# A change to a kernel

A Trainium2 kernel in Tile for eight cores. Each change is traced through the code before it is run; then its result is given, and at the end why.

## The inputs

From the reference program:

~~~python
kernel_name = 'mk_metaformer_d1_conv_nchw2048_r4_c02cf1'
_drawn_inputs = setup_float32
def setup_float32(seed: int=0):
    np.random.seed(seed)
    _w = jnp.asarray
    def _rec_inputs():
        import jax
        import jax.numpy as jnp
        _gk = jax.random.key(0)
        x = -0.0002221 + 1 * jax.random.normal(jax.random.fold_in(_gk, 1), (16, 512, 24, 8), jnp.float32)
        return x
    x = _rec_inputs()
    def _L0_conv_setup():
        import jax, jax.numpy as jnp
        from jax import lax
        import numpy as np
        B, C, H, W = (16, 512, 24, 8)
        CR = C // 8
        key = jax.random.key(0)
        k1, k2, k3, k4 = jax.random.split(key, 4)
        x = jax.random.normal(k1, (B, C, H, W), dtype=jnp.float32)
        fc1_w = jax.random.normal(k2, (CR, C), dtype=jnp.float32) * (1.0 / np.sqrt(C))
        fc2_w = jax.random.normal(k3, (C, CR), dtype=jnp.float32) * (1.0 / np.sqrt(CR))
        sa_w = jax.random.normal(k4, (1, 2, 7, 7), dtype=jnp.float32) * 0.1
        return {'x': x, 'fc1_w': fc1_w, 'fc2_w': fc2_w, 'sa_w': sa_w}
    _L0_conv_all = _L0_conv_setup()
    _L0_conv_in = {k: v for k, v in _L0_conv_all.items() if k in ('fc1_w', 'fc2_w', 'sa_w')}
    del _L0_conv_all
    def _L0_ffn_setup():
        import jax, jax.numpy as jnp
        import numpy as np
        EPS = 1e-05
        def _bitlinear(x, w):
            rms = jax.lax.rsqrt(jnp.maximum(jnp.mean(w * w), EPS))
            w_quant = jnp.clip(jnp.round(w * rms), -1.0, 1.0) / rms
            w_quant = jax.lax.stop_gradient(w_quant - w) + w
            scale = 127.0 / jnp.maximum(jnp.max(jnp.abs(x), axis=-1, keepdims=True), EPS)
            x_quant = jnp.clip(jnp.round(x * scale), -128.0, 127.0) / scale
            x_quant = jax.lax.stop_gradient(x_quant - x) + x
            return jnp.einsum('bsd,fd->bsf', x_quant, w_quant)
        key = jax.random.key(0)
        k1, k2, k3 = jax.random.split(key, 3)
        n_embd, d_ff = (512, 2048)
        B, S = (4, 512)
        x = jax.random.normal(k1, (B, S, n_embd), dtype=jnp.float32)
        w1 = jax.random.normal(k2, (d_ff, n_embd), dtype=jnp.float32) * 0.02
        w2 = jax.random.normal(k3, (n_embd, d_ff), dtype=jnp.float32) * 0.02
        return {'x': x, 'w1': w1, 'w2': w2}
    _L0_ffn_all = _L0_ffn_setup()
    _L0_ffn_in = {k: v for k, v in _L0_ffn_all.items() if k in ('w1', 'w2')}
    del _L0_ffn_all
    return {'x': x, 'L0_conv_fc1_w': _L0_conv_in['fc1_w'], 'L0_conv_fc2_w': _L0_conv_in['fc2_w'], 'L0_conv_sa_w': _L0_conv_in['sa_w'], 'L0_ffn_w1': _L0_ffn_in['w1'], 'L0_ffn_w2': _L0_ffn_in['w2']}
def setup_float32(seed=0):
    import zlib
    import numpy as np
    out = dict(_drawn_inputs(seed))
    spreads = {}
    factors = {}
    for name, (base, spread) in spreads.items():
        noise = np.random.default_rng([zlib.crc32(name.encode()), seed]).standard_normal(out[name].shape)
        drawn = base * np.exp(spread * noise) if base else spread * noise
        out[name] = jnp.asarray(drawn.astype(out[name].dtype))
    for name, factor in factors.items():
        out[name] = (out[name] * factor).astype(out[name].dtype)
    return out
def setup_inputs():
    return {k: jnp.asarray(v).astype(jnp.bfloat16) for k, v in setup_float32(0).items()}
~~~

## The kernel

This version passes the check below.

~~~python
import concourse.bass as bass
from concourse import mybir
from concourse.libnrt import (
    PhysicalAddress,
    get_dma_mask_from_physical,
    logical_to_physical_core_id,
)
from concourse.masks import make_identity
F32 = mybir.dt.float32
BF = mybir.dt.bfloat16
FP16 = mybir.dt.float16
ALU = mybir.AluOpType
ACT = mybir.ActivationFunctionType
AX = mybir.AxisListType
MAGIC = 1536.0
MESH = ("core_a", "core_b", "hbm")
PIECES = {0: [(0, 0, 128), (1, 0, 64)], 1: [(1, 64, 128), (2, 0, 128)]}
def input_shard_spec():
    return {
        "x": (MESH, None, None, None),
        "L0_ffn_w1": (MESH, None),
        "L0_ffn_w2": (None, MESH),
    }
def kernel(tc, ins, outs):
    nc = tc.nc
    x, fc1, fc2, saw = ins["x"], ins["L0_conv_fc1_w"], ins["L0_conv_fc2_w"], ins["L0_conv_sa_w"]
    w1, w2 = ins["L0_ffn_w1"], ins["L0_ffn_w2"]
    out = outs[0]
    V, S, T, G, SY = nc.vector, nc.scalar, nc.tensor, nc.gpsimd, nc.sync
    ET = mybir.EngineType
    with (
        tc.sbuf_pool(name="const", bufs=1) as cp,
        tc.tile_pool(name="dram", bufs=1, space=bass.MemoryType.DRAM) as dp,
        tc.psum_pool(name="ps", bufs=1) as pp,
    ):
        def psA(shape, dt, name):
            return pp.tile(shape, dt, tag="A", bufs=4, name=name)
        def psT(shape, dt, name):
            return pp.tile(shape, dt, tag="T", bufs=2, name=name)
        def psM(shape, dt, name):
            return pp.tile(shape, dt, tag="M", bufs=2, name=name)
        def sb(shape, dt, name):
            return cp.tile(shape, dt, name=name, tag=name, bufs=1)
        sumall = [sb([1, 8, 2], F32, f"sumall{k}") for k in range(2)]
        w1all = [sb([128, 8, 4, 128], BF, f"w1all{i}") for i in range(2)]
        w2all = sb([128, 8, 2, 512], BF, "w2all")
        gath = [[sb([128, 4, 384], BF, f"gath{k}{d}") for d in range(2)] for k in range(4)]
        xs = sb([128, 2, 4, 192], BF, "xs")
        xv = x.rearrange("b (p j) h w -> p b j (h w)", j=4)
        w1r = sb([128, 2, 512], BF, "w1r")
        w2r = sb([128, 4, 256], BF, "w2r")
        fc1r = sb([64, 512], BF, "fc1r")
        fc2r = sb([128, 4, 64], BF, "fc2r")
        pad = sb([94, 15], BF, "pad")
        V.memset(pad[:], 0.0)
        for ch in range(2):
            (SY if ch else S).dma_start(out=pad[ch * 47 + 20:ch * 47 + 27, 4:11], in_=saw[0, ch])
        SY.dma_start(out=xs[:, 0], in_=xv[:, 0])
        SY.dma_start(out=xs[:, 1], in_=xv[:, 1])
        SY.dma_start(out=w1r[:], in_=w1.rearrange("(i p) c -> p i c", i=2))
        SY.dma_start(out=fc1r[:], in_=fc1[:, :])
        SY.dma_start(out=fc2r[:], in_=fc2.rearrange("(p j) r -> p j r", j=4))
        cc_cm = tc.collective(
            replica_groups=[list(range(8))],
            shared_outs=[*[t[:] for t in sumall], *[t[:] for t in w1all], w2all[:], *[g[:] for p in gath for g in p]], sems=13)
        cc = cc_cm.__enter__()
        ms_cm = tc.manual_schedule(engines={ET.PE, ET.DVE, ET.Activation, ET.Pool})
        ms_cm.__enter__()
        warm = sb([128, 1], F32, "warm")
        V.memset(warm[:], 0.0)
        S.activation(warm[:], warm[:], ACT.Gelu)
        idb = sb([128, 128], BF, "idb")
        make_identity(nc, idb[:])
        ones = sb([128, 128], F32, "ones")
        V.memset(ones[:], 1.0)
        nhalf = sb([128, 1], F32, "nhalf")
        V.memset(nhalf[:], -0.5)
        eps2 = sb([128, 1], F32, "eps2")
        V.memset(eps2[:], 1e-5)
        phalf = sb([128, 1], F32, "phalf")
        V.memset(phalf[:], 0.5)
        idh = sb([128, 128], FP16, "idh")
        make_identity(nc, idh[:])
        idf = sb([128, 128], F32, "idf")
        G.tensor_copy(idf[:], idb[:])
        rev = sb([96, 96], BF, "rev")
        G.memset(rev[:], 0.0)
        G.affine_select(out=rev[:], in_=rev[:], compare_op=ALU.not_equal, fill=1.0,
                        base=-95, pattern=[[1, 96]], channel_multiplier=1)
        sel = sb([128, 3, 2], BF, "sel")
        V.memset(sel[:], 0.0)
        V.memset(sel[:, 0, 0:1], 1.0)
        V.memset(sel[0:64, 1, 0:1], 1.0)
        V.memset(sel[64:128, 1, 1:2], 1.0)
        V.memset(sel[:, 2, 1:2], 1.0)
        NP = 47 * 15
        pd = dp.tile([94, 15], BF, name="pd")
        S.dma_start(out=pd[:], in_=pad[:])
        S.dma_start(out=w2r[:], in_=w2.rearrange("(p j) f -> p j f", j=4))
        traw = []
        for hf in range(2):
            t = sb([96, 2, 360], BF, f"thalf{hf}")
            for ch in range(2):
                src = pd[0:1, 0:1]
                src = bass.AP(tensor=src.tensor, offset=src.offset + ch * NP + hf * 12 * 15,
                              ap=[[15, 12], [1, 8], [1, 353]])
                SY.dma_start(out=t[:, ch, 0:353], in_=src)
            traw.append(t)
        xt = [sb([128, 512], BF, f"xt{c}") for c in range(3)]
        xn = [sb([128, 512], BF, f"xn{c}") for c in range(3)]
        px, stt, mv, rs1 = {}, {}, {}, {}
        pT = [pp.tile([128, 2, 384], BF, tag="A", bufs=4, name=f"xnT{h}") for h in range(2)]
        def x_transposes(c, psl, v):
            if c not in px:
                px[c] = (psA if c == 2 else psT)([128, 512], BF, "xp")
            for j in range(4):
                T.transpose(px[c][psl, j * 128:(j + 1) * 128], v[:, j, :], idb[:])
        def ln1_bn(c):
            st = stt[c] = sb([128, 6], F32, f"st{c}")
            V.bn_stats(st[:], px[c][:])
            if c < 2:
                S.copy(xt[c][:], px[c][:])
        def ln1_stats(c, mid=None):
            st = stt[c]
            m = mv[c] = sb([128, 2], F32, f"mv{c}")
            V.bn_aggr(m[:], st[:])
            if mid:
                mid()
            V.tensor_scalar(out=m[:, 1:2], in0=m[:, 1:2], scalar1=1e-6, scalar2=None, op0=ALU.add)
            rs1[c] = sb([128, 1], F32, f"rs{c}")
            G.tensor_tensor(out=rs1[c][:], in0=m[:, 1:2], in1=nhalf[:], op=ALU.pow)
        def ln1_apply(c):
            V.tensor_scalar(out=xn[c][:], in0=(px if c == 2 else xt)[c][:], scalar1=mv[c][:, 0:1], scalar2=rs1[c][:],
                            op0=ALU.subtract, op1=ALU.mult)
        def ln1_transposes(c):
            for j in range(4):
                T.transpose(pT[j // 2][:, j % 2, c * 128:(c + 1) * 128], xn[c][:, j * 128:(j + 1) * 128], idb[:])
        ssum = sb([128, 2], F32, "ssum")
        mysum = sb([1, 2, 2], F32, "mysum")
        def sumsq(k, w):
            junk = sb([128, 1024], BF, f"sqw{k}")
            S.activation(junk[:], w, ACT.Square, accum_out=ssum[:, k:k + 1])
        def send_sum(k):
            pm = psM([1, 2], F32, "pm_sum")
            for n in range(2):
                T.matmul(pm[:, n:n + 1], lhsT=ones[:, 0:1], rhs=ssum[:, k:k + 1], start=True, stop=True)
            return pm
        def send_sum2(k, pm):
            (S.copy if k else V.tensor_copy)(mysum[:, k, :], pm[:])
            inc = cc.remote_dma_broadcast_einops(sumall[k][:], mysum[:, k, :], remote_sem=cc.sems[k],
                                                 repeat="R p f -> S p R f")
            cc.wait_inc(cc.sems[k], inc, acquire=[sumall[k][:]])
        th = [sb([128, 1], F32, f"th{k}") for k in range(2)]
        th2 = [sb([128, 1], F32, f"th2{k}") for k in range(2)]
        def threshold(k):
            pm = psM([128, 16], F32, "pm_bc")
            T.matmul(pm[:], lhsT=ones[0:1, :], rhs=sumall[k][:].rearrange("o r k -> o (r k)"), start=True, stop=True)
            return pm
        ggs = [sb([128, 1], F32, f"gg{k}") for k in range(2)]
        def threshold2(k, pm, step):
            gg = ggs[k]
            if step == 0:
                V.tensor_reduce(gg[:], pm[:], axis=AX.X, op=ALU.add)
                return
            V.tensor_scalar(out=gg[:], in0=gg[:], scalar1=0.125 / (2048 * 512), scalar2=0.25e-5, op0=ALU.mult, op1=ALU.max)
            G.tensor_tensor(out=th[k][:], in0=gg[:], in1=phalf[:], op=ALU.pow)
        def rms_scale(k):
            G.tensor_scalar(out=th2[k][:], in0=th[k][:], scalar1=2.0 if k else 2.0 / 512.0, scalar2=0.0, op0=ALU.mult, op1=ALU.add)
        def ternary(k, wt, allt, sem, name, E, mid=None, fill=lambda n: None):
            sh = [128, 4, wt.shape[-1]] if k == 0 else list(wt.shape)
            pos = sb(sh, BF, f"wpos{name}")
            neg = sb(sh, BF, f"wneg{name}")
            q = sb(sh, BF, f"wq{name}")
            fill(0)
            E.tensor_scalar(out=pos[:], in0=wt, scalar1=th[k][:], scalar2=None, op0=ALU.is_gt)
            fill(1)
            E.tensor_scalar(out=neg[:], in0=wt, scalar1=-1.0, scalar2=th[k][:], op0=ALU.mult, op1=ALU.is_gt)
            fill(2)
            if mid:
                mid()
            E.tensor_tensor(out=q[:], in0=pos[:], in1=neg[:], op=ALU.subtract)
            fl = allt[:].rearrange("p r a b -> p r (a b)")
            inc = cc.remote_dma_broadcast_einops(fl, q[:].rearrange("p a b -> p (a b)"),
                                                 remote_sem=sem, repeat="R p f -> S p R f")
            cc.wait_inc(sem, inc, acquire=[allt[:]])
        thalf = []
        def conv_compact():
            for hf in range(2):
                tcmp = sb([96, 2, 24, 8], BF, f"tcmp{hf}")
                G.tensor_copy(tcmp[:], traw[hf][:].rearrange("p c (h w) -> p c h w", w=15)[:, :, :, 0:8])
                thalf.append(tcmp[:].rearrange("p c h w -> p c (h w)"))
        tz = {}
        TZ = {"A": (0, 0, 0, 128, 0), "B": (0, 0, 128, 64, 0), "C": (1, 64, 0, 64, 64), "D": (1, 0, 64, 128, 64)}
        for name in "ABCD":
            tz[name] = sb([128, 2, 256], BF, f"tz{name}")
            V.memset(tz[name][:, :, 192 * (1 - TZ[name][0]):192 * (1 - TZ[name][0]) + 64], 0.0)
        def toeplitz(name):
            b, prow, t0, nt, c0 = TZ[name]
            pt = psT([128, 2, 192], BF, "tzp")
            for ch in range(2):
                for hf in range(2):
                    T.matmul(
                        pt[prow:prow + nt, ch, 96 * (1 - hf):96 * (1 - hf) + 96],
                        lhsT=thalf[hf][:, ch, t0:t0 + nt], rhs=rev[:], is_transpose=True)
            S.copy(tz[name][prow:prow + nt, :, c0:c0 + 192], pt[prow:prow + nt, :, :])
        x1 = [sb([128, 512], BF, f"x1_{c}") for c in range(3)]
        xsum = [sb([128, 1], F32, f"xsum{c}") for c in range(3)]
        yy = [sb([128, 512], BF, f"yy_{c}") for c in range(3)]
        xnT = sb([128, 4, 384], BF, "xnT")
        pool = [sb([128, 4, 2], BF, f"pool{b}") for b in range(2)]
        hs = [sb([64, 1], BF, f"hs{b}") for b in range(2)]
        tca = [sb([128, 512], BF, f"tca{b}") for b in range(2)]
        cak2 = [sb([128, 4], BF, f"cak2{b}") for b in range(2)]
        ssb = [sb([128, 2, 2], BF, f"ssb{b}") for b in range(2)]
        tg = [sb([128, 2], F32, f"tg{b}") for b in range(2)]
        pca = {}
        def at_avg(b):
            pv = psM([128, 4], F32, "pm_avg")
            cs = [c for c, _, _ in PIECES[b]]
            for j in range(4):
                for n, c in enumerate(cs):
                    T.matmul(pv[:, j:j + 1], lhsT=xn[c][:, j * 128:(j + 1) * 128], rhs=sel[:, c, b:b + 1],
                             start=(n == 0), stop=(n == len(cs) - 1))
            S.mul(pool[b][:, :, 0], pv[:], 1.0 / 192.0)
        def at_xnT(b):
            bs = slice(b * 192, (b + 1) * 192)
            for h in range(2):
                S.copy(xnT[:, 2 * h:2 * h + 2, bs], pT[h][:, :, bs])
        fold = sb([128, 4, 168], BF, "fold")
        def at_max_fold(b, step):
            o = b * 192
            if step == 0:
                V.tensor_tensor(out=fold[:, :, 0:96], in0=xnT[:, :, o:o + 96], in1=xnT[:, :, o + 96:o + 192], op=ALU.max)
            elif step == 1:
                V.tensor_tensor(out=fold[:, :, 96:144], in0=fold[:, :, 0:48], in1=fold[:, :, 48:96], op=ALU.max)
            elif step == 2:
                V.tensor_tensor(out=fold[:, :, 144:168], in0=fold[:, :, 96:120], in1=fold[:, :, 120:144], op=ALU.max)
            else:
                V.tensor_reduce(pool[b][:, :, 1], fold[:, :, 144:168], axis=AX.X, op=ALU.max)
        def at_max(b, h):
            bs = slice(b * 192, (b + 1) * 192)
            V.tensor_reduce(pool[b][:, 2 * h:2 * h + 2, 1], pT[h][:, :, bs], axis=AX.X, op=ALU.max)
        def at_fc1(b):
            ph = psM([64, 2], F32, "pm_h")
            for j in range(4):
                T.matmul(ph[:], lhsT=fc1T[:, j, :], rhs=pool[b][:, j, :], start=(j == 0), stop=(j == 3))
            return ph
        def at_relu(b, ph):
            hr = sb([64, 2], F32, f"hr{b}")
            V.tensor_scalar(out=hr[:], in0=ph[:], scalar1=0.0, scalar2=0.0, op0=ALU.max, op1=ALU.add, accum_out=hs[b][:])
        def at_fc2(b):
            pc = pca[b] = psA([128, 512], F32, "pca")
            T.matmul(pc[:], lhsT=hs[b][:].to_broadcast([64, 128]), rhs=fc2T[:], start=True, stop=True)
            pk = psM([128, 4], F32, "pm_col")
            for j in range(4):
                T.matmul(pk[:, j:j + 1], lhsT=fc2T[:, j * 128:(j + 1) * 128], rhs=hs[b][:], start=True, stop=True)
            S.activation(tca[b][:], pc[:], ACT.Tanh, scale=0.5)
            cak = sb([128, 4], F32, f"cak{b}")
            S.activation(cak[:], pk[:], ACT.Tanh, scale=0.5)
            return cak
        def at_gain(b, cak):
            V.tensor_scalar(out=tca[b][:], in0=tca[b][:], scalar1=1.0, scalar2=None, op0=ALU.add)
            V.tensor_scalar(out=cak2[b][:], in0=cak[:], scalar1=0.5 / 512, scalar2=0.5 / 512, op0=ALU.mult, op1=ALU.add)
        def at_mean(b):
            psv = psM([128, 2], F32, "pm_sv")
            if b == 0:
                cols = [(0, 0, 128), (1, 128, 192)]
            else:
                cols = [(0, 128, 256), (1, 256, 384)]
            for n, k0, k1_ in cols:
                for j in range(4):
                    T.matmul(psv[0:k1_ - k0, n:n + 1], lhsT=xnT[:, j, k0:k1_], rhs=cak2[b][:, j:j + 1], start=(j == 0), stop=(j == 3))
            for n, k0, k1_ in cols:
                S.copy(ssb[b][0:k1_ - k0, 0, n:n + 1], psv[0:k1_ - k0, n:n + 1])
        def at_y(b):
            for n, (c, p0, p1) in enumerate(PIECES[b]):
                V.tensor_tensor_reduce(out=yy[c][p0:p1, :], in0=tca[b][p0:p1, :], in1=xn[c][p0:p1, :], scale=0.5,
                                       scalar=-3.0e38, op0=ALU.mult, op1=ALU.max,
                                       accum_out=ssb[b][p0:p1, 1, n:n + 1])
        def at_conv(b, n):
            pg = psM([128, 1], F32, "pm_g")
            k = 0
            for ch in range(2):
                for pn, (tn, (c, p0, p1)) in enumerate(zip("AB" if b == 0 else "CD", PIECES[b])):
                    T.matmul(pg[:], lhsT=tz[tn][p0:p1, ch, n * 128:(n + 1) * 128],
                             rhs=ssb[b][p0:p1, ch, pn:pn + 1], start=(k == 0), stop=(k == 3))
                    k += 1
            S.activation(tg[b][:, n:n + 1], pg[:], ACT.Tanh, scale=0.5)
        def at_gate(b, n):
            V.tensor_scalar(out=tg[b][:, n:n + 1], in0=tg[b][:, n:n + 1], scalar1=0.5, scalar2=0.5, op0=ALU.mult, op1=ALU.add)
        def at_out(b, n):
            c, p0, p1 = PIECES[b][n]
            V.scalar_tensor_tensor(out=x1[c][p0:p1, :], in0=yy[c][p0:p1, :], scalar=tg[b][p0:p1, n:n + 1],
                                   in1=xt[c][p0:p1, :], op0=ALU.mult, op1=ALU.add, accum_out=xsum[c][p0:p1, :])
        w1v = [w[:].rearrange("p r j f -> p j r f") for w in w1all]
        q1T = [sb([128, 4, 128], BF, f"q1T{c}") for c in range(3)]
        q2T = [sb([128, 16, 128], BF, f"q2T{c}") for c in range(3)]
        k1 = [sb([128, 1], F32, f"k1{c}") for c in range(3)]
        hm = [sb([128, 8], F32, f"hm{c}") for c in range(3)]
        hmj = [sb([128, 4], F32, f"hmj{c}") for c in range(3)]
        k1a = [sb([128, 1], F32, f"k1a{c}") for c in range(3)]
        hh = [sb([128, 2048], BF, f"h{c}") for c in range(3)]
        def norm2(c, fill=lambda n: None):
            xc = sb([128, 512], BF, f"xc{c}")
            fill(0)
            V.tensor_scalar(out=xc[:], in0=x1[c][:], scalar1=512.0, scalar2=xsum[c][:], op0=ALU.mult, op1=ALU.subtract)
            fill(1)
            am = sb([128, 4], F32, f"am{c}")
            V.tensor_reduce(am[:, 0:1], xc[:], axis=AX.X, op=ALU.max, apply_absolute_value=True)
            fill(2)
            V.tensor_scalar(out=am[:, 1:2], in0=am[:, 0:1], scalar1=512.0 * 1e-5 * (1e-5 ** 0.5), scalar2=1.0 / 127.0,
                            op0=ALU.max, op1=ALU.mult)
            fill(3)
            V.reciprocal(am[:, 2:3], am[:, 1:2])
            q1 = sb([128, 512], FP16, f"q1{c}")
            V.tensor_scalar(out=q1[:], in0=xc[:], scalar1=am[:, 2:3], scalar2=MAGIC, op0=ALU.mult, op1=ALU.add)
            return q1, am, xc
        vsum = [sb([128, 2], F32, f"vs{c}") for c in range(3)]
        def norm2_sq(c, xc):
            sqc = sb([128, 512], BF, f"sqc{c}")
            S.activation(sqc[:], xc[:], ACT.Square, scale=1.0 / 512.0, accum_out=vsum[c][:, 0:1])
            S.activation(vsum[c][:, 1:2], vsum[c][:, 0:1], ACT.Identity, scale=1.0 / 512.0, bias=eps2[:])
        def norm2_rs(c, am):
            vs = vsum[c]
            G.tensor_tensor(out=k1a[c][:], in0=am[:, 1:2], in1=th2[0][:], op=ALU.mult)
            rs = sb([128, 1], F32, f"rs2{c}")
            G.tensor_tensor(out=rs[:], in0=vs[:, 1:2], in1=nhalf[:], op=ALU.pow)
            return rs
        def fc1_transposes():
            pt = psT([128, 4, 64], BF, "fc1p")
            for j in range(4):
                T.transpose(pt[:, j, :], fc1r[:, j:512:4], idb[0:64, 0:64])
            S.copy(fc1T[:], pt[:])
        def fc2_transposes():
            pt = psT([64, 512], BF, "fc2p")
            for j in range(4):
                T.transpose(pt[:, j * 128:(j + 1) * 128], fc2r[:, j, :], idb[:])
            S.copy(fc2T[:], pt[:])
        fc1T = sb([128, 4, 64], BF, "fc1T")
        fc2T = sb([64, 512], BF, "fc2T")
        w1t = sb([128, 4, 256], BF, "w1t")
        w2t = sb([128, 2, 512], BF, "w2t")
        def w1_transposes():
            pt = psT([128, 4, 256], BF, "w1p")
            for j in range(4):
                for i in range(2):
                    T.transpose(pt[:, j, i * 128:(i + 1) * 128], w1r[:, i, j:512:4], idb[:])
            S.copy(w1t[:], pt[:])
        def w2_transposes():
            pt = psA([128, 2, 512], BF, "w2p")
            for j in range(4):
                for i in range(2):
                    T.transpose(pt[:, i, j * 128:(j + 1) * 128], w2r[:, j, i * 128:(i + 1) * 128], idb[:])
            return pt
        def q1_transposes(c, q1):
            for h in range(2):
                pq = psT([128, 2, 128], FP16, "q1p")
                for j in range(2):
                    jj = 2 * h + j
                    T.transpose(pq[:, j, :], q1[:, jj * 128:(jj + 1) * 128], idh[:])
                S.activation(q1T[c][:, 2 * h:2 * h + 2, :], pq[:], ACT.Copy, bias=-MAGIC)
        def k1_scale(c, am, rs):
            G.tensor_tensor(out=k1[c][:], in0=k1a[c][:], in1=rs[:], op=ALU.mult)
        def mm1_group(c, n, mid=None):
            pa = psA([128, 512], F32, "pa")
            for j in range(4):
                T.matmul(pa[:], lhsT=q1T[c][:, j, :], rhs=w1v[n // 2][:, j, 4 * (n % 2):4 * (n % 2) + 4, :], start=(j == 0), stop=(j == 3))
                if mid and j in mid:
                    mid[j]()
            S.activation(hh[c][:, n * 512:(n + 1) * 512], pa[:], ACT.Gelu, scale=k1[c][:])
        def hmax(c, n):
            V.tensor_reduce(hm[c][:, n:n + 1], hh[c][:, n * 512:(n + 1) * 512], axis=AX.X, op=ALU.max, apply_absolute_value=True)
        q2 = [sb([128, 2048], FP16, f"q2{c}") for c in range(3)]
        def quant2(c):
            m = hm[c]
            V.tensor_scalar(out=hmj[c][:], in0=m[:, 0:4], scalar1=1.0 / 127.0, scalar2=1e-5 / 127.0,
                            op0=ALU.mult, op1=ALU.max, accum_out=m[:, 5:6])
            V.reciprocal(m[:, 6:7], m[:, 5:6])
            for hf in range(2):
                hs_ = slice(hf * 1024, (hf + 1) * 1024)
                V.tensor_scalar(out=q2[c][:, hs_], in0=hh[c][:, hs_], scalar1=m[:, 6:7], scalar2=MAGIC, op0=ALU.mult, op1=ALU.add)
            G.tensor_tensor(out=m[:, 7:8], in0=m[:, 5:6], in1=th2[1][:], op=ALU.mult)
        def q2_transposes(c, hf, eng):
            pq = psT([128, 8, 128], FP16, "q2p")
            for k in range(8):
                T.transpose(pq[:, k, :], q2[c][:, (hf * 8 + k) * 128:(hf * 8 + k + 1) * 128], idh[:])
            dst = q2T[c][:, hf * 8:hf * 8 + 8, :]
            if eng is S:
                S.activation(dst, pq[:], ACT.Copy, bias=-MAGIC)
            else:
                V.tensor_scalar(out=dst, in0=pq[:], scalar1=-MAGIC, scalar2=None, op0=ALU.add)
        oT = {(b, hf): sb([128, 2, 192], BF, f"oT{b}{hf}") for b in range(2) for hf in range(2)}
        oo = [sb([128, 512], BF, f"o{c}") for c in range(3)]
        ov = out.rearrange("(r b) (p j) h w -> b p r (j h w)", b=2, j=4)
        def send(b, hf, last=False):
            k = 2 * b + hf
            sems = cc.sems[5 + 2 * k:7 + 2 * k]
            src = oT[b, hf][:].rearrange("p j t -> p (j t)")
            dst = ov[b][:, :, hf * 384:(hf + 1) * 384]
            for arm in tc.SwitchCoreId([ET.Pool, ET.SP, *([ET.Activation] if last else [])], n=256):
                node = arm.node_id_4
                rank = arm.logical % 8
                home = arm.logical - rank
                phys = [logical_to_physical_core_id(home + r, node, trn_type="TRN2") for r in range(8)]
                masks = [get_dma_mask_from_physical(p, phys[0]) for p in phys]
                if rank == 0:
                    cc.wait_entry_barrier(synchronizes=[g[:] for g in gath[k]])
                    SY.dma_start(out=dst[:, 0, :], in_=src)
                    for d, first in ((0, 1), (1, 0)):
                        total = sum(bin(m).count("1") for m in masks[4 * d + first:4 * d + 4])
                        cc.wait_inc(sems[d], total, acquire=[gath[k][d][:]])
                        (S if last and d else SY).dma_start(out=dst[:, 4 * d + first:4 * d + 4, :], in_=gath[k][d][:, first:4, :])
                else:
                    pa = PhysicalAddress.from_phys(phys[0], node_id=node)
                    cc.remote_dma(gath[k][rank // 4][:, rank % 4, :], src, remote_sem=sems[rank // 4], pid=pa.pnc,
                                  routing_id=pa.rid, dma_engine_mask=masks[rank])
        def mm2(c, cs_, mid=None):
            po = psA([128, cs_.stop - cs_.start], F32, "po")
            for k in range(16):
                n, rr = k // 4, k % 4
                T.matmul(po[:], lhsT=q2T[c][:, k, :], rhs=w2all[:, 4 * (n % 2) + rr, n // 2, cs_], start=(k == 0), stop=(k == 15))
                if mid and k in mid:
                    mid[k]()
            V.scalar_tensor_tensor(out=oo[c][:, cs_], in0=po[:], scalar=hm[c][:, 7:8], in1=x1[c][:, cs_], op0=ALU.mult, op1=ALU.add)
        x1T = sb([128, 4, 128], BF, "x1T")
        k2b = sb([128, 128], F32, "k2b")
        def last_x1T():
            pq = psT([128, 4, 128], BF, "x1p")
            for j in range(4):
                T.transpose(pq[:, j, :], x1[2][:, j * 128:(j + 1) * 128], idb[:])
            S.copy(x1T[:], pq[:])
        def last_k2():
            pk = psM([128, 128], F32, "pm_k2")
            T.matmul(pk[:], lhsT=hm[2][:, 7:8].to_broadcast([128, 128]), rhs=idf[:], start=True, stop=True)
            S.copy(k2b[:], pk[:])
        def mm2_last(order, mid=None):
            po = {j: psA([128, 128], F32, "poT") for j, _ in order}
            n_done = 0
            for j, half in order:
                for k in range(8 * half, 8 * half + 8):
                    n, rr = k // 4, k % 4
                    T.matmul(po[j][:], lhsT=w2all[:, 4 * (n % 2) + rr, n // 2, j * 128:(j + 1) * 128], rhs=q2T[2][:, k, :],
                             start=(k == 0), stop=(k == 15))
                    if mid and n_done in mid:
                        mid[n_done]()
                    n_done += 1
                if half == 1:
                    tmp = sb([128, 128], F32, f"otmp{j}")
                    V.tensor_tensor(out=tmp[:], in0=po[j][:], in1=k2b[:], op=ALU.mult)
                    V.tensor_tensor(out=oT[1, j // 2][:, j % 2, 64:192], in0=tmp[:], in1=x1T[:, j, :], op=ALU.add)
        def out_half(c, hf):
            pq = psT([128, 2, 128], BF, "op")
            for j in range(2):
                jj = 2 * hf + j
                T.transpose(pq[:, j, :], oo[c][:, jj * 128:(jj + 1) * 128], idb[:])
            if c == 0:
                S.copy(oT[0, hf][:, :, 0:128], pq[:])
            else:
                S.copy(oT[0, hf][:, :, 128:192], pq[:, :, 0:64])
                S.copy(oT[1, hf][:, :, 0:64], pq[:, :, 64:128])
        H0, H1 = slice(0, 256), slice(256, 512)
        x_transposes(0, slice(0, 128), xs[:, 0, :, 0:128])
        x_transposes(1, slice(0, 64), xs[:, 0, :, 128:192])
        ln1_bn(0)
        ln1_stats(0)
        x_transposes(1, slice(64, 128), xs[:, 1, :, 0:64])
        x_transposes(2, slice(0, 128), xs[:, 1, :, 64:192])
        sumsq(0, w1r[:].rearrange("p i c -> p (i c)"))
        ln1_bn(1)
        ln1_stats(1)
        ln1_apply(0)
        w1_transposes()
        pm = send_sum(0)
        send_sum2(0, pm)
        ln1_apply(1)
        ln1_transposes(0)
        fc1_transposes()
        sumsq(1, w2r[:].rearrange("p i c -> p (i c)"))
        ln1_transposes(1)
        ln1_bn(2)
        at_max(0, 0)
        ln1_stats(2, lambda: at_max(0, 1))
        at_avg(0)
        fc2_transposes()
        pm = threshold(0)
        ph = at_fc1(0)
        threshold2(0, pm, 0)
        threshold2(0, pm, 1)
        at_relu(0, ph)
        pm1 = send_sum(1)
        at_xnT(0)
        conv_compact()
        send_sum2(1, pm1)
        cak = at_fc2(0)
        ln1_apply(2)
        ln1_transposes(2)
        at_xnT(1)
        toeplitz("A")
        toeplitz("B")
        at_avg(1)
        ternary(0, w1t[:, :, 0:128], w1all[0], cc.sems[2], "1a", V)
        at_gain(0, cak)
        at_mean(0)
        at_y(0)
        rms_scale(0)
        at_conv(0, 0)
        at_conv(0, 1)
        pend = {}
        toeplitz("C")
        toeplitz("D")
        def gate0():
            at_max_fold(1, 3)
            at_gate(0, 0)
            at_out(0, 0)
            pend["ph"] = at_fc1(1)
            pend["t"] = threshold(1)
            at_relu(1, pend["ph"])
        ternary(0, w1t[:, :, 128:256], w1all[1], cc.sems[3], "1b", V, gate0, lambda n: at_max_fold(1, n))
        cak = at_fc2(1)
        pt = w2_transposes()
        def fill0(n):
            if n == 1:
                threshold2(1, pend["t"], 0)
            elif n == 2:
                threshold2(1, pend["t"], 1)
                rms_scale(1)
        n2 = norm2(0, fill0)
        norm2_sq(0, n2[2])
        rs = norm2_rs(0, n2[1])
        k1_scale(0, n2[1], rs)
        at_gate(0, 1)
        at_gain(1, cak)
        busy = psM([128, 512], F32, "busy")
        T.matmul(busy[:], lhsT=idb[:], rhs=xn[0][:], start=True, stop=True)
        T.matmul(busy[:, 0:64], lhsT=idb[:], rhs=xn[0][:, 0:64], start=True, stop=True)
        q1_transposes(0, n2[0])
        at_mean(1)
        S.copy(w2t[:, 0], pt[:, 0])
        at_y(1)
        T.matmul(busy[:, 0:320], lhsT=idb[:], rhs=xn[0][:, 0:320], start=True, stop=True)
        at_out(0, 1)
        S.copy(w2t[:, 1], pt[:, 1])
        mm1_group(0, 0, {0: lambda: at_conv(1, 0), 3: lambda: (S.copy(xt[2][:], px[2][:]), at_conv(1, 1))})
        def fill1(n):
            if n == 3:
                at_gate(1, 1)
        at_gate(1, 0)
        at_out(1, 0)
        n2 = norm2(1, fill1)
        norm2_sq(1, n2[2])
        rs = norm2_rs(1, n2[1])
        k1_scale(1, n2[1], rs)
        mm1_group(0, 1)
        at_out(1, 1)
        def n2_2():
            pend["n2"] = norm2(2)
        ternary(1, w2t[:], w2all, cc.sems[4], "2", V, n2_2)
        mm1_group(0, 2, {3: lambda: q1_transposes(1, n2[0])})
        mm1_group(0, 3)
        n2 = pend["n2"]
        mm1_group(1, 0)
        mm1_group(1, 1)
        q1_transposes(2, n2[0])
        norm2_sq(2, n2[2])
        rs = norm2_rs(2, n2[1])
        k1_scale(2, n2[1], rs)
        hmax(0, 0)
        hmax(0, 1)
        hmax(0, 2)
        hmax(0, 3)
        quant2(0)
        mm1_group(1, 2)
        mm1_group(1, 3)
        hmax(1, 0)
        hmax(1, 1)
        mm1_group(2, 0)
        hmax(1, 2)
        mm1_group(2, 1, {1: last_x1T})
        hmax(1, 3)
        quant2(1)
        mm1_group(2, 2)
        q2_transposes(0, 0, S)
        hmax(2, 0)
        mm1_group(2, 3)
        q2_transposes(0, 1, S)
        hmax(2, 1)
        hmax(2, 2)
        hmax(2, 3)
        quant2(2)
        mm2(0, H0, {2: lambda: q2_transposes(1, 0, S), 10: lambda: q2_transposes(1, 1, S)})
        mm2(1, H0, {9: lambda: q2_transposes(2, 0, S), 13: lambda: out_half(0, 0)})
        mm2(0, H1, {8: lambda: (out_half(1, 0), send(0, 0))})
        mm2(1, H1, {6: lambda: out_half(0, 1)})
        mm2_last([(0, 0), (1, 0), (0, 1), (1, 1)],
                 {0: lambda: q2_transposes(2, 1, V), 3: lambda: (out_half(1, 1), send(0, 1)), 12: last_k2})
        send(1, 0)
        mm2_last([(2, 0), (2, 1)])
        mm2_last([(3, 0), (3, 1)])
        send(1, 1, True)
        ms_cm.__exit__(None, None, None)
        cc_cm.__exit__(None, None, None)
~~~

## The check

Each version is built for the chip and then run in the instruction-level simulator with its race detector on. The run must end, and the outputs must be finite and agree with the reference within bounds. A version can fail by a data race, a semaphore race, a deadlock, NaN or inf, wrong values, a read of memory that it has not written, or a refusal by the build. The simulator fills memory that was never written with NaN and refuses most reads of bytes that still belong to an earlier tile. Tile gives a tile its slot at its first write; tiles of one tag take their slots in the order in which the code first writes them, while other ready work may be reordered; a deadlock over slots is found when the kernel is built.

## Change 1, to the kernel above

~~~diff
--- before.py
+++ after.py
@@ -53,10 +53,10 @@
         fc2r = sb([128, 4, 64], BF, "fc2r")
         pad = sb([94, 15], BF, "pad")
         V.memset(pad[:], 0.0)
+        SY.dma_start(out=xs[:, 0], in_=xv[:, 0])
+        S.dma_start(out=xs[:, 1], in_=xv[:, 1])
         for ch in range(2):
-            (SY if ch else S).dma_start(out=pad[ch * 47 + 20:ch * 47 + 27, 4:11], in_=saw[0, ch])
-        SY.dma_start(out=xs[:, 0], in_=xv[:, 0])
-        SY.dma_start(out=xs[:, 1], in_=xv[:, 1])
+            S.dma_start(out=pad[ch * 47 + 20:ch * 47 + 27, 4:11], in_=saw[0, ch])
         SY.dma_start(out=w1r[:], in_=w1.rearrange("(i p) c -> p i c", i=2))
         SY.dma_start(out=fc1r[:], in_=fc1[:, :])
         SY.dma_start(out=fc2r[:], in_=fc2.rearrange("(p j) r -> p j r", j=4))
@@ -106,7 +106,7 @@
                               ap=[[15, 12], [1, 8], [1, 353]])
                 SY.dma_start(out=t[:, ch, 0:353], in_=src)
             traw.append(t)
-        xt = [sb([128, 512], BF, f"xt{c}") for c in range(3)]
+        nxt = [sb([128, 512], BF, f"nxt{c}") for c in range(3)]
         xn = [sb([128, 512], BF, f"xn{c}") for c in range(3)]
         px, stt, mv, rs1 = {}, {}, {}, {}
         pT = [pp.tile([128, 2, 384], BF, tag="A", bufs=4, name=f"xnT{h}") for h in range(2)]
@@ -118,35 +118,32 @@
         def ln1_bn(c):
             st = stt[c] = sb([128, 6], F32, f"st{c}")
             V.bn_stats(st[:], px[c][:])
-            if c < 2:
-                S.copy(xt[c][:], px[c][:])
-        def ln1_stats(c, mid=None):
-            st = stt[c]
+        def ln1_aggr(c):
             m = mv[c] = sb([128, 2], F32, f"mv{c}")
-            V.bn_aggr(m[:], st[:])
-            if mid:
-                mid()
-            V.tensor_scalar(out=m[:, 1:2], in0=m[:, 1:2], scalar1=1e-6, scalar2=None, op0=ALU.add)
+            V.bn_aggr(m[:], stt[c][:])
+            S.activation(nxt[c][:], px[c][:], ACT.Identity, scale=-1.0, bias=m[:, 0:1])
+        def ln1_rs(c):
+            m = mv[c]
+            ve = sb([128, 1], F32, f"ve{c}")
+            V.tensor_scalar(out=ve[:], in0=m[:, 1:2], scalar1=1e-6, scalar2=None, op0=ALU.add)
             rs1[c] = sb([128, 1], F32, f"rs{c}")
-            G.tensor_tensor(out=rs1[c][:], in0=m[:, 1:2], in1=nhalf[:], op=ALU.pow)
+            G.tensor_tensor(out=rs1[c][:], in0=ve[:], in1=nhalf[:], op=ALU.pow)
         def ln1_apply(c):
-            V.tensor_scalar(out=xn[c][:], in0=(px if c == 2 else xt)[c][:], scalar1=mv[c][:, 0:1], scalar2=rs1[c][:],
-                            op0=ALU.subtract, op1=ALU.mult)
+            V.tensor_scalar(out=xn[c][:], in0=nxt[c][:], scalar1=rs1[c][:], scalar2=-1.0, op0=ALU.mult, op1=ALU.mult)
         def ln1_transposes(c):
             for j in range(4):
                 T.transpose(pT[j // 2][:, j % 2, c * 128:(c + 1) * 128], xn[c][:, j * 128:(j + 1) * 128], idb[:])
-        ssum = sb([128, 2], F32, "ssum")
+        ssum = sb([128, 4], F32, "ssum")
         mysum = sb([1, 2, 2], F32, "mysum")
-        def sumsq(k, w):
-            junk = sb([128, 1024], BF, f"sqw{k}")
-            S.activation(junk[:], w, ACT.Square, accum_out=ssum[:, k:k + 1])
+        def sumsq(k, i, w):
+            junk = sb([128, 512], BF, f"sqw{k}{i}")
+            S.activation(junk[:], w, ACT.Square, accum_out=ssum[:, 2 * k + i:2 * k + i + 1])
         def send_sum(k):
             pm = psM([1, 2], F32, "pm_sum")
-            for n in range(2):
-                T.matmul(pm[:, n:n + 1], lhsT=ones[:, 0:1], rhs=ssum[:, k:k + 1], start=True, stop=True)
+            T.matmul(pm[:], lhsT=ones[:, 0:1], rhs=ssum[:, 2 * k:2 * k + 2], start=True, stop=True)
             return pm
         def send_sum2(k, pm):
-            (S.copy if k else V.tensor_copy)(mysum[:, k, :], pm[:])
+            S.copy(mysum[:, k, :], pm[:])
             inc = cc.remote_dma_broadcast_einops(sumall[k][:], mysum[:, k, :], remote_sem=cc.sems[k],
                                                  repeat="R p f -> S p R f")
             cc.wait_inc(cc.sems[k], inc, acquire=[sumall[k][:]])
@@ -162,10 +159,10 @@
             if step == 0:
                 V.tensor_reduce(gg[:], pm[:], axis=AX.X, op=ALU.add)
                 return
-            V.tensor_scalar(out=gg[:], in0=gg[:], scalar1=0.125 / (2048 * 512), scalar2=0.25e-5, op0=ALU.mult, op1=ALU.max)
+            V.tensor_scalar(out=gg[:], in0=gg[:], scalar1=0.25 / (2048 * 512), scalar2=0.25e-5, op0=ALU.mult, op1=ALU.max)
             G.tensor_tensor(out=th[k][:], in0=gg[:], in1=phalf[:], op=ALU.pow)
         def rms_scale(k):
-            G.tensor_scalar(out=th2[k][:], in0=th[k][:], scalar1=2.0 if k else 2.0 / 512.0, scalar2=0.0, op0=ALU.mult, op1=ALU.add)
+            G.tensor_scalar(out=th2[k][:], in0=th[k][:], scalar1=2.0, scalar2=0.0, op0=ALU.mult, op1=ALU.add)
         def ternary(k, wt, allt, sem, name, E, mid=None, fill=lambda n: None):
             sh = [128, 4, wt.shape[-1]] if k == 0 else list(wt.shape)
             pos = sb(sh, BF, f"wpos{name}")
@@ -178,7 +175,7 @@
             fill(2)
             if mid:
                 mid()
-            E.tensor_tensor(out=q[:], in0=pos[:], in1=neg[:], op=ALU.subtract)
+            G.tensor_tensor(out=q[:], in0=pos[:], in1=neg[:], op=ALU.subtract)
             fl = allt[:].rearrange("p r a b -> p r (a b)")
             inc = cc.remote_dma_broadcast_einops(fl, q[:].rearrange("p a b -> p (a b)"),
                                                  remote_sem=sem, repeat="R p f -> S p R f")
@@ -204,7 +201,9 @@
                         lhsT=thalf[hf][:, ch, t0:t0 + nt], rhs=rev[:], is_transpose=True)
             S.copy(tz[name][prow:prow + nt, :, c0:c0 + 192], pt[prow:prow + nt, :, :])
         x1 = [sb([128, 512], BF, f"x1_{c}") for c in range(3)]
-        xsum = [sb([128, 1], F32, f"xsum{c}") for c in range(3)]
+        xc = [sb([128, 512], BF, f"xc{c}") for c in range(3)]
+        avf = [sb([128, 1], F32, f"avf{c}") for c in range(3)]
+        mean1 = [sb([128, 1], F32, f"mean1{c}") for c in range(3)]
         yy = [sb([128, 512], BF, f"yy_{c}") for c in range(3)]
         xnT = sb([128, 4, 384], BF, "xnT")
         pool = [sb([128, 4, 2], BF, f"pool{b}") for b in range(2)]
@@ -237,9 +236,11 @@
                 V.tensor_tensor(out=fold[:, :, 144:168], in0=fold[:, :, 96:120], in1=fold[:, :, 120:144], op=ALU.max)
             else:
                 V.tensor_reduce(pool[b][:, :, 1], fold[:, :, 144:168], axis=AX.X, op=ALU.max)
-        def at_max(b, h):
-            bs = slice(b * 192, (b + 1) * 192)
-            V.tensor_reduce(pool[b][:, 2 * h:2 * h + 2, 1], pT[h][:, :, bs], axis=AX.X, op=ALU.max)
+        pmx = sb([128, 2, 4], BF, "pmx")
+        def at_max0(part, h):
+            V.tensor_reduce(pmx[:, part, 2 * h:2 * h + 2], pT[h][:, :, 128 * part:128 + 64 * part], axis=AX.X, op=ALU.max)
+        def at_max0_join():
+            V.tensor_tensor(out=pool[0][:, :, 1], in0=pmx[:, 0, :], in1=pmx[:, 1, :], op=ALU.max)
         def at_fc1(b):
             ph = psM([64, 2], F32, "pm_h")
             for j in range(4):
@@ -247,7 +248,8 @@
             return ph
         def at_relu(b, ph):
             hr = sb([64, 2], F32, f"hr{b}")
-            V.tensor_scalar(out=hr[:], in0=ph[:], scalar1=0.0, scalar2=0.0, op0=ALU.max, op1=ALU.add, accum_out=hs[b][:])
+            with nc.allow_low_precision(reason="a sum of two values, rounded once for the matmul"):
+                S.activation(hr[:], ph[:], ACT.Relu, accum_out=hs[b][:])
         def at_fc2(b):
             pc = pca[b] = psA([128, 512], F32, "pca")
             T.matmul(pc[:], lhsT=hs[b][:].to_broadcast([64, 128]), rhs=fc2T[:], start=True, stop=True)
@@ -272,6 +274,8 @@
                     T.matmul(psv[0:k1_ - k0, n:n + 1], lhsT=xnT[:, j, k0:k1_], rhs=cak2[b][:, j:j + 1], start=(j == 0), stop=(j == 3))
             for n, k0, k1_ in cols:
                 S.copy(ssb[b][0:k1_ - k0, 0, n:n + 1], psv[0:k1_ - k0, n:n + 1])
+            for n, (c, p0, p1) in enumerate(PIECES[b]):
+                S.copy(avf[c][p0:p1, :], psv[p0:p1, n:n + 1])
         def at_y(b):
             for n, (c, p0, p1) in enumerate(PIECES[b]):
                 V.tensor_tensor_reduce(out=yy[c][p0:p1, :], in0=tca[b][p0:p1, :], in1=xn[c][p0:p1, :], scale=0.5,
@@ -288,10 +292,19 @@
             S.activation(tg[b][:, n:n + 1], pg[:], ACT.Tanh, scale=0.5)
         def at_gate(b, n):
             V.tensor_scalar(out=tg[b][:, n:n + 1], in0=tg[b][:, n:n + 1], scalar1=0.5, scalar2=0.5, op0=ALU.mult, op1=ALU.add)
+        def at_center(b, n):
+            c, p0, p1 = PIECES[b][n]
+            V.tensor_scalar(out=yy[c][p0:p1, :], in0=yy[c][p0:p1, :], scalar1=avf[c][p0:p1, :], scalar2=None, op0=ALU.subtract)
         def at_out(b, n):
             c, p0, p1 = PIECES[b][n]
-            V.scalar_tensor_tensor(out=x1[c][p0:p1, :], in0=yy[c][p0:p1, :], scalar=tg[b][p0:p1, n:n + 1],
-                                   in1=xt[c][p0:p1, :], op0=ALU.mult, op1=ALU.add, accum_out=xsum[c][p0:p1, :])
+            V.scalar_tensor_tensor(out=xc[c][p0:p1, :], in0=yy[c][p0:p1, :], scalar=tg[b][p0:p1, n:n + 1],
+                                   in1=nxt[c][p0:p1, :], op0=ALU.mult, op1=ALU.subtract)
+        def at_res(b, n):
+            c, p0, p1 = PIECES[b][n]
+            G.tensor_scalar(out=mean1[c][p0:p1, :], in0=avf[c][p0:p1, :], scalar1=tg[b][p0:p1, n:n + 1],
+                            scalar2=mv[c][p0:p1, 0:1], op0=ALU.mult, op1=ALU.add)
+        def residual(c):
+            G.tensor_scalar(out=x1[c][:], in0=xc[c][:], scalar1=mean1[c][:], scalar2=None, op0=ALU.add)
         w1v = [w[:].rearrange("p r j f -> p j r f") for w in w1all]
         q1T = [sb([128, 4, 128], BF, f"q1T{c}") for c in range(3)]
         q2T = [sb([128, 16, 128], BF, f"q2T{c}") for c in range(3)]
@@ -301,24 +314,20 @@
         k1a = [sb([128, 1], F32, f"k1a{c}") for c in range(3)]
         hh = [sb([128, 2048], BF, f"h{c}") for c in range(3)]
         def norm2(c, fill=lambda n: None):
-            xc = sb([128, 512], BF, f"xc{c}")
-            fill(0)
-            V.tensor_scalar(out=xc[:], in0=x1[c][:], scalar1=512.0, scalar2=xsum[c][:], op0=ALU.mult, op1=ALU.subtract)
+            am = sb([128, 4], F32, f"am{c}")
             fill(1)
-            am = sb([128, 4], F32, f"am{c}")
-            V.tensor_reduce(am[:, 0:1], xc[:], axis=AX.X, op=ALU.max, apply_absolute_value=True)
+            V.tensor_reduce(am[:, 0:1], xc[c][:], axis=AX.X, op=ALU.max, apply_absolute_value=True)
             fill(2)
-            V.tensor_scalar(out=am[:, 1:2], in0=am[:, 0:1], scalar1=512.0 * 1e-5 * (1e-5 ** 0.5), scalar2=1.0 / 127.0,
+            V.tensor_scalar(out=am[:, 1:2], in0=am[:, 0:1], scalar1=1e-5 * (1e-5 ** 0.5), scalar2=1.0 / 127.0,
                             op0=ALU.max, op1=ALU.mult)
             fill(3)
-            V.reciprocal(am[:, 2:3], am[:, 1:2])
             q1 = sb([128, 512], FP16, f"q1{c}")
-            V.tensor_scalar(out=q1[:], in0=xc[:], scalar1=am[:, 2:3], scalar2=MAGIC, op0=ALU.mult, op1=ALU.add)
-            return q1, am, xc
+            V.tensor_scalar(out=q1[:], in0=xc[c][:], scalar1=am[:, 1:2], scalar2=MAGIC, op0=ALU.divide, op1=ALU.add)
+            return q1, am
         vsum = [sb([128, 2], F32, f"vs{c}") for c in range(3)]
-        def norm2_sq(c, xc):
+        def norm2_sq(c):
             sqc = sb([128, 512], BF, f"sqc{c}")
-            S.activation(sqc[:], xc[:], ACT.Square, scale=1.0 / 512.0, accum_out=vsum[c][:, 0:1])
+            S.activation(sqc[:], xc[c][:], ACT.Square, accum_out=vsum[c][:, 0:1])
             S.activation(vsum[c][:, 1:2], vsum[c][:, 0:1], ACT.Identity, scale=1.0 / 512.0, bias=eps2[:])
         def norm2_rs(c, am):
             vs = vsum[c]
@@ -345,7 +354,7 @@
             for j in range(4):
                 for i in range(2):
                     T.transpose(pt[:, j, i * 128:(i + 1) * 128], w1r[:, i, j:512:4], idb[:])
-            S.copy(w1t[:], pt[:])
+            return pt
         def w2_transposes():
             pt = psA([128, 2, 512], BF, "w2p")
             for j in range(4):
@@ -462,52 +471,63 @@
         x_transposes(0, slice(0, 128), xs[:, 0, :, 0:128])
         x_transposes(1, slice(0, 64), xs[:, 0, :, 128:192])
         ln1_bn(0)
-        ln1_stats(0)
         x_transposes(1, slice(64, 128), xs[:, 1, :, 0:64])
         x_transposes(2, slice(0, 128), xs[:, 1, :, 64:192])
-        sumsq(0, w1r[:].rearrange("p i c -> p (i c)"))
+        sumsq(0, 0, w1r[:, 0])
+        ln1_aggr(0)
+        ln1_rs(0)
         ln1_bn(1)
-        ln1_stats(1)
+        sumsq(0, 1, w1r[:, 1])
+        ln1_aggr(1)
+        ln1_rs(1)
         ln1_apply(0)
-        w1_transposes()
+        pt = w1_transposes()
+        ln1_transposes(0)
         pm = send_sum(0)
         send_sum2(0, pm)
         ln1_apply(1)
-        ln1_transposes(0)
         fc1_transposes()
-        sumsq(1, w2r[:].rearrange("p i c -> p (i c)"))
         ln1_transposes(1)
-        ln1_bn(2)
-        at_max(0, 0)
-        ln1_stats(2, lambda: at_max(0, 1))
+        S.copy(w1t[:, 0:2], pt[:, 0:2])
+        for h in range(2):
+            at_max0(0, h)
+        for h in range(2):
+            at_max0(1, h)
+        at_max0_join()
         at_avg(0)
         fc2_transposes()
+        ph = at_fc1(0)
+        ln1_bn(2)
+        at_relu(0, ph)
+        cak = at_fc2(0)
         pm = threshold(0)
-        ph = at_fc1(0)
+        ln1_aggr(2)
         threshold2(0, pm, 0)
+        ln1_rs(2)
         threshold2(0, pm, 1)
-        at_relu(0, ph)
-        pm1 = send_sum(1)
+        S.copy(w1t[:, 2:4], pt[:, 2:4])
         at_xnT(0)
         conv_compact()
+        ln1_apply(2)
+        sumsq(1, 0, w2r[:, 0:2].rearrange("p i c -> p (i c)"))
+        sumsq(1, 1, w2r[:, 2:4].rearrange("p i c -> p (i c)"))
+        pm1 = send_sum(1)
         send_sum2(1, pm1)
-        cak = at_fc2(0)
-        ln1_apply(2)
         ln1_transposes(2)
-        at_xnT(1)
+        at_mean(0)
+        at_gain(0, cak)
+        at_y(0)
         toeplitz("A")
         toeplitz("B")
+        at_xnT(1)
         at_avg(1)
-        ternary(0, w1t[:, :, 0:128], w1all[0], cc.sems[2], "1a", V)
-        at_gain(0, cak)
-        at_mean(0)
-        at_y(0)
-        rms_scale(0)
         at_conv(0, 0)
         at_conv(0, 1)
         pend = {}
         toeplitz("C")
         toeplitz("D")
+        at_center(0, 0)
+        ternary(0, w1t[:, :, 0:128], w1all[0], cc.sems[2], "1a", V)
         def gate0():
             at_max_fold(1, 3)
             at_gate(0, 0)
@@ -515,6 +535,7 @@
             pend["ph"] = at_fc1(1)
             pend["t"] = threshold(1)
             at_relu(1, pend["ph"])
+        rms_scale(0)
         ternary(0, w1t[:, :, 128:256], w1all[1], cc.sems[3], "1b", V, gate0, lambda n: at_max_fold(1, n))
         cak = at_fc2(1)
         pt = w2_transposes()
@@ -525,7 +546,7 @@
                 threshold2(1, pend["t"], 1)
                 rms_scale(1)
         n2 = norm2(0, fill0)
-        norm2_sq(0, n2[2])
+        norm2_sq(0)
         rs = norm2_rs(0, n2[1])
         k1_scale(0, n2[1], rs)
         at_gate(0, 1)
@@ -538,16 +559,23 @@
         S.copy(w2t[:, 0], pt[:, 0])
         at_y(1)
         T.matmul(busy[:, 0:320], lhsT=idb[:], rhs=xn[0][:, 0:320], start=True, stop=True)
+        at_center(0, 1)
         at_out(0, 1)
+        at_res(0, 0)
+        at_res(0, 1)
+        residual(0)
         S.copy(w2t[:, 1], pt[:, 1])
-        mm1_group(0, 0, {0: lambda: at_conv(1, 0), 3: lambda: (S.copy(xt[2][:], px[2][:]), at_conv(1, 1))})
+        mm1_group(0, 0, {0: lambda: at_conv(1, 0), 3: lambda: at_conv(1, 1)})
+        at_center(1, 0)
+        at_gate(1, 0)
+        at_out(1, 0)
         def fill1(n):
             if n == 3:
+                at_center(1, 1)
+            elif n == 2:
                 at_gate(1, 1)
-        at_gate(1, 0)
-        at_out(1, 0)
         n2 = norm2(1, fill1)
-        norm2_sq(1, n2[2])
+        norm2_sq(1)
         rs = norm2_rs(1, n2[1])
         k1_scale(1, n2[1], rs)
         mm1_group(0, 1)
@@ -561,9 +589,13 @@
         mm1_group(1, 0)
         mm1_group(1, 1)
         q1_transposes(2, n2[0])
-        norm2_sq(2, n2[2])
+        norm2_sq(2)
         rs = norm2_rs(2, n2[1])
         k1_scale(2, n2[1], rs)
+        at_res(1, 0)
+        at_res(1, 1)
+        residual(1)
+        residual(2)
         hmax(0, 0)
         hmax(0, 1)
         hmax(0, 2)
~~~

### Trace

1. The diff, hunk by hunk.
- Input DMAs: `xs` loads move ahead of the `pad` loads; `xs[:, 1]` and both `pad` loads go to `S`.
- `xt` becomes `nxt`, three [128,512] BF tiles.
- LN1 splits into `ln1_aggr`, `ln1_rs` and `ln1_apply`; new `ve{c}`; `nxt` is written by ACT from `px`.
- `ssum` grows to [128,4]; `sumsq` takes an index `i`; `send_sum` is one matmul; `send_sum2` always copies on `S`.
- Threshold constant 0.125 becomes 0.25; the `rms_scale` constant becomes 2.0 for both k.
- The subtract in `ternary` moves to `G`.
- `xsum` goes; `xc`, `avf`, `mean1` arrive.
- `at_max` becomes `at_max0` and `at_max0_join` with `pmx`; `at_relu` goes to ACT under `allow_low_precision`.
- `at_mean` also writes `avf`; new `at_center`, `at_res`, `residual`; `at_out` writes `xc`.
- `norm2` and `norm2_sq` use `xc[c]`, and `norm2` uses `ALU.divide`; `w1_transposes` returns its tag T tile.
- The main sequence is reordered.

2. Input DMAs. `V.memset(pad[:], 0.0)` still stands before both `pad` loads, and `pd` is loaded from `pad` later. Tile tracks these tiles, so queue choice alters only timing. Closed.

3. LN1 algebra. `S.activation(nxt..., ACT.Identity, scale=-1.0, bias=m[:, 0:1])` gives mean − x. `ln1_apply` gives nxt·rs·(−1) = (x − mean)·rs, the old xn. `ve` holds variance + 1e-6, and `rs1` is its power −0.5. Every `ln1_rs(c)` is followed by its `ln1_apply(c)`. ScalarE computes `func(scale * in + bias)` and accepts a [128,1] bias, as the Trainium skill's page "ScalarE: Activation LUTs" states. Closed.

4. Sums. `sumsq(0,0)` and `sumsq(0,1)` write `ssum` columns 0 and 1, both before `send_sum(0)`; k=1 writes columns 2 and 3 from `w2r[:, 0:2]` and `w2r[:, 2:4]`, 512 elements each, matching `junk`. The matmul has lhsT [128,1] and rhs [128,2], giving [1,2]. The old code sent the total twice, so sixteen values summed to 2T and 0.125·2T = 0.25·T. Now they sum to T, with constant 0.25. The values agree.

5. Tag T, two slots. `px[0]` and `px[1]` take both. `w1p` is first written after `ln1_aggr(0)`, whose ACT read is the last of `px[0]`. `fc1p` follows the last read of `px[1]`. `w1p` is now held until `S.copy(w1t[:, 2:4], pt[:, 2:4])`; could `fc2p` starve? `fc1p` is freed by `S.copy(fc1T[:], pt[:])`, which precedes `fc2_transposes` on ACT, so `fc2p` takes that slot. `toeplitz("A")` comes after the `w1t` copies. No cycle here.

6. Tag M, two slots, in first-write order: pm_sum, pm_avg, pm_h, pm_col, pm_bc, pm_sum, pm_sv. Each releases at a reader placed before the allocation two further on: `S.copy(mysum)` before pm_h's matmul, `S.mul(pool)` before pm_col, `at_relu` before pm_bc, the tanh on pm_col before the second pm_sum, `threshold2(0, pm, 0)` before pm_sv. Closed.

7. Max pooling for image 0. Part 0 reads columns 0:128, part 1 reads 128:192; `pmx` is [128,2,4], and h fills 0:2 and 2:4. All four writes precede `at_max0_join`, which writes `pool[0][:, :, 1]` before `at_fc1(0)`. `at_avg(0)` fills `pool[0][:, :, 0]` too. Closed.

8. Centring. `cak2` carries (tanh+1)·0.5/512, so psv is the channel mean of y, and `avf` is its copy. For b=0, `avf[0][0:128]` comes from psv column 0 and `avf[1][0:64]` from column 1; for b=1, `avf[1][64:128]` comes from rows 64:128 of column 0 and `avf[2]` from column 1. The matmuls write all of those rows. `xc` = (y − avf)·g + x − mean and `mean1` = avf·g + mean, so x1 is rebuilt by `residual`. The 512 factor vanishes consistently from `norm2`, `norm2_sq` and `rms_scale`. The algebra holds.

9. The reordered sequence for image 0: who writes each operand first? `at_fc2(0)` returns `cak`, reading `hs[0]` from `at_relu(0, ph)`: fine. Then the new lines read `ln1_transposes(2)`, `at_mean(0)`, `at_gain(0, cak)`, `at_y(0)`. In `at_mean(0)` the matmul is
`T.matmul(psv[0:k1_ - k0, n:n + 1], lhsT=xnT[:, j, k0:k1_], rhs=cak2[b][:, j:j + 1], ...)`.
Its lhsT is columns 0:192 of `xnT`, filled by `at_xnT(0)` earlier. Its rhs is `cak2[0]`.

10. Does anything write `cak2[0]` before that? `cak2` is created by `sb([128, 4], BF, f"cak2{b}")`, with no memset. The only writer is in `at_gain`: `V.tensor_scalar(out=cak2[b][:], in0=cak[:], ...)`. The note on `at_fc2` is that it writes `tca[b]` and the local `cak`, not `cak2`. In the old sequence `at_gain(0, cak)` stood directly before `at_mean(0)`; the new one swaps the two calls. For b=1 the order is still `at_gain(1, cak)` and then `at_mean(1)`.

11. Could scheduling repair the order? The dependency recorder works from the order in which instructions are traced. At the trace of the n=0, j=0 matmul, `cak2[0]` has no earlier write, so no read-after-write edge exists; the later `V.tensor_scalar` in `at_gain(0, cak)` can only be ordered after the matmul, as a write after a read. PE, DVE and Activation also stand under `manual_schedule`. All eight matmuls of `at_mean(0)`, j 0 to 3 for n 0 and 1, therefore read four BF columns that nobody has written. The tag is private, `bufs=1`, and the tile does not even hold a slot until its first write, which comes afterwards. The suspicion stands on every schedule.

12. Remaining places, briefly. `at_center(0,0)` follows `at_y(0)` and precedes `gate0`. `at_center(0,1)`, `(1,0)` and `(1,1)` each precede their `at_out`. `at_res` on Pool reads only SBUF tiles (`avf`, `tg`, `mv`), which suits the Trainium skill's page "PSUM — Partial Sum Buffer": GpSimd cannot touch PSUM. `residual(2)` precedes `last_x1T`. `norm2` no longer calls `fill(0)`, and neither `fill0` nor `fill1` acts on 0. `ALU.divide` and the bf16 `accum_out` of ACT may raise a builder check, but the printed lines give no refusal, and the latter is wrapped in `allow_low_precision`.

13. Weighing. The algebra, sums and slot orders close; one fault stands: `at_mean(0)` reads `cak2[0]` ahead of its only write. If the read were let through, NaN would spread into `psv`, `ssb[0]` and `avf`, but the read of unwritten memory comes first. The forecast is a failure by that read.

Verdict before the run: it reads memory that it has not written, or goes out of bounds (chance of passing: 3 in 100).

### Result

The version read memory that it had not written, or went out of bounds.

~~~text
concourse.bass_interp.WorkerFailure: Worker process crashed during simulation: 1 (exit code 1), 2 (exit code 1), 3 (exit code 1), 4 (exit code 1), 5 (exit code 1), 6 (exit code 1), 7 (exit code 1), 8 (exit code 1)
Worker 1 raised RuntimeError: Attempt to read data for sbuf tensor cak20_223 (id: 77) accessed memory that's uninitialized
(The other workers' errors are in this exception's `raised`, and on stderr.)
~~~

## Trying a fix

Steps 9 to 11 found it: `cak20_223` is likely `cak2{b}` for b = 0 with a suffix, and `at_mean(0)` reads it before `at_gain(0, cak)` writes it. The repair needs the write traced first, so the two calls swap. Image 1 already has that order.

~~~diff
--- before.py
+++ after.py
@@ -515,6 +515,6 @@
         send_sum2(1, pm1)
         ln1_transposes(2)
+        at_gain(0, cak)
         at_mean(0)
-        at_gain(0, cak)
         at_y(0)
         toeplitz("A")
~~~

With the swap, `cak2[0]` is written from a `cak` that `at_fc2(0)` has already produced, so the matmuls wait for it. No tile or count is added, and the order of first writes in tags A, T and M is unchanged. What remains is a fault hidden behind the crash: rounding of `nxt` and the centred `xc`, or the partial writes of `mean1[1]` read by `residual(1)` on Pool. The algebra closes, so a pass is likely. Chance of passing: 87 in 100.

The patched version stopped with an error in the simulator.

~~~text
concourse.bass_interp.WorkerFailure: Worker process crashed during simulation: 1 (exit code 1), 2 (exit code 1), 4 (exit code 1), 6 (exit code 1), 7 (exit code 1)
Worker 1 raised NotImplementedError: DVE TensorScalarPtr wait:S[DVE_88]>=53 out=[dt.float16@q10_540_set:[[512, 128], [1, 512]]] in=[dt.bfloat16@xc0_204_set:[[512, 128], [1, 512]], dt.float32@am0_533_set+1:[[4, 128], [1, 1]], 1536] op0=AluOpType.divide reverse0=False op1=AluOpType.add reverse1=False apply_transpose=False is_tensor_scalar_addr=False is_scalar_tensor_tensor=False is_tensor_tensor_scan=False negate_second_output=False  update:S[DVE_88]++1 layer=timed_kernel: divide has no VectorE implementation on trn2 (neuron-cc rejects it); use GpSimd
(The other workers' errors are in this exception's `raised`, and on stderr.)
~~~

### A second try, on top of the first

The first fault is gone: worker 1 no longer reports `cak20_223` and now stops later, on a fault that the first one hid. The message names a DVE instruction with output `q10_540_set` (FP16, 512 columns), inputs `xc0_204_set` and `am0_533_set+1`, constant 1536, `op0=AluOpType.divide` and `op1=AluOpType.add`. That is the `q1` line of `norm2(0, fill0)`: `am[:, 1:2]` is column 1 and 1536 is `MAGIC`. The message says that divide has no VectorE implementation on trn2. Change 1 set this off by dropping the reciprocal and dividing instead; step 12 left it open. The repair must supply 1/`am[:, 1:2]` to a multiply. Column 2 of `am` is free again, so `V.reciprocal` fills it. One edit covers all three `norm2` calls; no other printed line divides this way.

~~~diff
--- before.py
+++ after.py
@@ -322,6 +322,7 @@
                             op0=ALU.max, op1=ALU.mult)
             fill(3)
+            V.reciprocal(am[:, 2:3], am[:, 1:2])
             q1 = sb([128, 512], FP16, f"q1{c}")
-            V.tensor_scalar(out=q1[:], in0=xc[c][:], scalar1=am[:, 1:2], scalar2=MAGIC, op0=ALU.divide, op1=ALU.add)
+            V.tensor_scalar(out=q1[:], in0=xc[c][:], scalar1=am[:, 2:3], scalar2=MAGIC, op0=ALU.mult, op1=ALU.add)
             return q1, am
         vsum = [sb([128, 2], F32, f"vs{c}") for c in range(3)]
~~~

The passing kernel computes `q1` by the same reciprocal and multiply, so VectorE has both operations. `am` is [128,4], so column 2 exists, and no tile or slot is added. `am[:, 1:2]` is at least a positive floor over 127, so the reciprocal stays finite. What may still show is a later fault: the values after the bf16 rounding of `nxt` and `xc`, or the `mean1` and `residual` steps on Pool. The algebra closes, so a pass is likely. Chance of passing: 87 in 100.

The patched version passed the check.

The run confirms both hunks together; the swap alone stopped at the divide, the second hunk was never run alone, and nothing was run on a chip. The patch cures both faults: `cak2[0]` is written before it is read, and `q1` uses operations that VectorE has. It adds no ordering beyond the data dependences of the two hunks and gives up only the change's single-instruction division in `norm2`. The printed code shows no other place to mend.

## Why change 1 failed

The first rule is the check's: a matmul's read of an `rhs` that was never written is refused. Tile makes a read-after-write edge only to a write already traced, and orders the later write after the read, so no schedule could help. Before the change only the call order, `at_gain(0, cak)` directly before `at_mean(0)`, protected these lines. On a chip the matmuls would take whatever the SBUF bytes hold instead of the gains, so the spatial mean would be wrong. Not run.

The second rule comes from the simulator's message: on trn2 VectorE has no implementation of divide, and neuron-cc rejects it. The original `norm2` kept to this with `V.reciprocal` and a multiply. The first fault hid the second, because all eight matmuls of `at_mean(0)` come before `norm2(0, fill0)` in the data flow: `xc[0]` depends on `avf[0]`, which the four matmuls of column 0 produce, and on the gate `tg[0]`, which `at_conv(0, 0)` computes from both columns. The build for the check had let the operation through, so only a run that got that far could show it.

The trace in hindsight. The forecast was right about the first failure. Steps 9 to 11 decided it. Recounted: eight matmuls, sixteen gathered sums with 0.125·2T = 0.25·T, seven tag M tiles up to pm_sv. Step 12 left open whether the builder would refuse `ALU.divide` or the bf16 `accum_out`. The build refused neither, but the simulator refused the divide once the first fault was gone, so the failing version held two faults and step 13's "one fault stands" counted one too few. The bf16 `accum_out` is still in the patched version, which passed. That pass supports the closed steps on sums, slots and centring in the simulator only.

To carry over. When a change reorders calls to helper functions that share tiles through the enclosing scope, check for every call, moved or not, that the writer of each tile it reads is still called earlier, because Tile orders only what was traced in that order. Check also that the engine implements each operation that the change brings in: a build that goes through does not show it.
